# A change to a kernel

A Trainium2 kernel in raw Bass. Each change is traced through the code before it is run; then its result is given, and at the end why.

## The inputs

The reference program's inputs, by name, type and shape:

~~~text
x: float32 [32, 64, 1024]
itok_B_0_15: int32 [32]
L0_cond_weights: float32 [16, 64, 64]
L0_ffn_w: float32 [1024, 1024]
L0_ffn_b: float32 [1024]
L1_cond_weights: float32 [16, 64, 64]
L1_ffn_q_weight: int32 [1024, 1024]
L1_ffn_q_scale: float32 [16384]
L1_ffn_bias: float32 [1024]
L1_ffn_lora_A: float32 [8, 1024]
L1_ffn_lora_B: float32 [1024, 8]
~~~

## The kernel

This version passes the check below.

~~~python
from contextlib import ExitStack
import numpy as np
import concourse.bass as bass
from concourse import mybir
F32 = mybir.dt.float32
F32R = mybir.dt.float32r
I32 = mybir.dt.int32
ALU = mybir.AluOpType
ACT = mybir.ActivationFunctionType
P = 128
BANK = 512
THRESHOLD = 0.05
LORA_SCALING = 32.0 / 8.0
NF4_LEVELS = [-1.0, -0.6961928009986877, -0.5250730514526367, -0.39491748809814453,
              -0.28444138169288635, -0.18477343022823334, -0.09105003625154495, 0.0,
              0.07958029955625534, 0.16093020141124725, 0.24611230194568634, 0.33791524171829224,
              0.44070982933044434, 0.5626170039176941, 0.7229568362236023, 1.0]
NF4_ZERO = 7
def line_through(a, level_a, b, level_b):
    f = np.float32
    want = (f(level_a), f(level_b))
    def near(v):
        up = down = f(v)
        yield up
        for _ in range(200):
            up, down = np.nextafter(up, f(9)), np.nextafter(down, f(-9))
            yield up
            yield down
    for slope in near((float(level_b) - float(level_a)) / (b - a)):
        for offset in near(float(level_a) - a * float(slope)):
            if all(f(q * float(slope) + float(offset)) == w for q, w in zip((a, b), want)):
                return float(slope), float(offset)
    raise ValueError("no such line")
def nf4_lines():
    f = np.float32
    lv = [f(x) for x in NF4_LEVELS]
    z = NF4_ZERO
    def first_line(a, b):
        want = abs(lv[a]), abs(lv[b])
        middle = (float(want[1]) - float(want[0])) / (b - a)
        for i in range(-8, 9):
            slope = f(middle + i * float(np.spacing(f(abs(middle)))))
            offset = f(-a * float(slope))
            add = f(float(want[0]) - (a * float(slope) + float(offset)))
            if all(f(f(q * float(slope) + float(offset)) + add) == w for q, w in zip((a, b), want)):
                return (float(slope), float(offset)), float(add)
        raise ValueError("no such line")
    sides = []
    for way in (1, -1):
        line, add = first_line(z + way, z + 2 * way)
        lines = [line]
        for k in (3, 5, 7):
            a, b = z + way * k, z + way * (k + 1)
            lines.append(line_through(a, abs(lv[a]), b, abs(lv[b])) if b >= 0 else (-0.5, 1.0))
        sides.append((lines, add))
    for q in range(16):
        value = []
        for lines, add in sides:
            first, *others = (f(q * float(f(s)) + float(f(o))) for s, o in lines)
            value.append(max(f(first + f(add)), *others, f(0)))
        assert value[0] - value[1] == lv[q], q
    return sides
def build(nc, x, itok, mix0, w0, b0, mix1, q_weight, q_scale, b1, lora_a, lora_b, out):
    B, C, T = x.shape
    NCOND = mix0.shape[0]
    G = q_scale.shape[0] * 64 // T // T * (T // 64)
    R = lora_a.shape[0]
    NT = B * C // P
    KB = T // P
    NH = T // BANK
    HB = KB // NH
    ND = KB * NH
    GH = G // NH
    NL = 4
    NC = NL - 1
    LR = 2
    SP = 4
    QS = 3
    NM = 4
    LAST = 2 * NT - 1
    F = 4
    XS = 4
    WARM = 10
    SB = NT
    NP = NT // 2
    assert C * 2 == P and NH == 2 and ND == NT and G == 16 and R == 8
    sides = nf4_lines()
    x_v = x.rearrange("(t s) c f -> t (s c) f", s=2)
    out_v = out.rearrange("(t s) c f -> t (s c) f", s=2)
    w0_v = w0.rearrange("(k p) o -> k p o", p=P)
    q_v = q_weight.rearrange("(h o p) (k i) -> h k p o i", h=NH, p=P, i=P)
    scale_v = q_scale.rearrange("(o p g) -> p o g", p=P, g=G)
    lora_b_v = lora_b.rearrange("(o p) r -> p o r", p=P)
    BOTH = ((0, 1, 4, 6), (2, 4, 6))
    SIGNED = tuple(tuple(k for k in range(KB) if k not in both) for both in BOTH)
    ABS = ((2, 3, 0, 1, 5, 4, 7, 6), (0, 1, 3, 2, 5, 4, 7, 6))
    B11, B21, B22, B12, T1, T2, T3, T4 = range(8)
    PIECES = [(j + HB * (r // 2), (0, 1, 1, 0)[r]) for j in range(HB) for r in range(4)]
    BLOCK = (B11, B12, B22, B21)
    A12, A11, S1, S2, S3, S4, A22 = range(7)
    PRODUCTS = ((A11, B11, 0), (A12, B21, 1), (S1, T1, 2), (S2, T2, 3), (S3, T3, 0), (S4, B22, 1),
                (A22, T4, 2))
    NPR = len(PRODUCTS)
    U, V = range(2)
    TAKES = ((0, 0, 0), (1, 0, 0), (3, U, None), (2, V, None), (4, 1, 0), (4, 1, 1), (5, 0, 1), (6, 1, 0))
    NTK = len(TAKES)
    SUMS = ((U, 1, 0), (V, 1, 1), (V, 0, 1))
    W_ORDER = [(B11, 1), (B21, 1), (B22, 1), (T1, 1), (B11, 0), (B21, 0), (B22, 0), (T1, 0),
               (T2, 0), (T2, 1), (T3, 0), (T3, 1)]
    NW = len(W_ORDER) + 2
    SPLIT = ([(c, j) for c in (T1, T2, T3) for j in range(HB - 1)] + [(c, HB - 1) for c in (T1, T2, T3)]
             + [(T4, j) for j in range(HB)])
    NTS = 4
    SPLIT_BY = {NH * NT - 3: 0, NH * NT - 2: 4, NH * NT - 1: 9, NH * NT: 10}
    LATE = (12, 13, 14, 15, 16)
    def share(total, m):
        m = min(m, NH * NT - 3)
        whole = 3 * NH * F + 10 * (NH * (NT - F) - 3)
        return total * (3 * min(m, NH * F) + 10 * max(0, m - NH * F)) // whole
    def lines_by(m):
        done = share(2 * NC * ND, m)
        if done == 0:
            return 0
        d, c = divmod(done - 1, 2 * NC)
        sign, j = divmod(c, NC)
        return max(share(2 * NL * ND, m), 2 * NL * d + NL * sign + j + 2)
    def ready_in(d):
        return next(m for m in range(NH * NT) if share(2 * NC * ND, m + 1) >= 2 * NC * (d + 1))
    def turned_in(d):
        return max(NH * F, ready_in(d) + 2)
    def blocks_before(d):
        return sum(BLOCK[e % 4] != B12 for e in range(d))
    def bank_of(q):
        if q >= NH * NT:
            return q % F
        return q % F if q < 2 * F else (q - 2 * F) % 3
    def had_bank(q):
        return max((p for p in range(q) if bank_of(p) == bank_of(q)), default=-1)
    with ExitStack() as ctx:
        def sb(name, shape, dt, until=ctx):
            return until.enter_context(nc.sbuf_tensor(name, shape, dt))
        def ps(name, shape):
            return ctx.enter_context(nc.psum_tensor(name, shape, F32))
        def sem(name):
            return ctx.enter_context(nc.semaphore(name))
        tok = sb("tok", [1, B], I32)
        b_raw = sb("b_raw", [P, KB, R], F32)
        X = sb("X", [P, XS, T], F32)
        hh = sb("hh", [P, 2, KB, P], F32R)
        hl = sb("hl", [P, 2, KB, P], F32R)
        ys = sb("ys", [P, F, BANK], F32)
        col_scale = sb("col_scale", [P, T], F32)
        bias = sb("bias", [P, T], F32)
        mix = sb("mix", [P, NM, P], F32)
        loraA = sb("loraA", [P, T], F32R)
        loraB = sb("loraB", [P, T], F32R)
        scales = sb("scales", [P, KB, G], F32)
        ident = sb("ident", [P, P], F32)
        ones = sb("ones", [P, P], F32)
        q_raw = sb("q_raw", [P, QS, HB, P], I32)
        side_p = sb("side_p", [P, SP, BANK], F32)
        side_n = sb("side_n", [P, BANK], F32)
        with ExitStack() as first_use:
            T0 = sb("T0", [P, NH, KB, BANK], F32R, first_use)
        side_S1 = sb("side_S1", [P, 2, BANK], F32R)
        plain_sums = sb("plain_sums", [P, KB - 2, BANK], F32)
        W_T4 = sb("W_T4", [P, 2, HB, BANK], F32R)
        with ExitStack() as first_use:
            x_first = sb("x_first", [P, F, T], F32, first_use)
        with ExitStack() as second_use:
            W01_sums = sb("W01_sums", [P, NW, 2, BANK], F32, second_use)
        W01 = sb("W01", [P, NW, 2, BANK], F32R)
        with ExitStack() as first_use:
            w_in = sb("w_in", [P, KB, T], F32, first_use)
            h23 = sb("h23", [P, 2, 2, KB, P], F32R, first_use)
            a_in = sb("a_in", [P, T], F32, first_use)
            b_wide = sb("b_wide", [P, KB, P], F32, first_use)
        with ExitStack() as second_use:
            W23_sums = sb("W23_sums", [P, NW, 2, BANK], F32, second_use)
        W23 = sb("W23", [P, NW, 2, BANK], F32R)
        def w1(part, c, j):
            if c == T4:
                return W_T4[:, part, j, :]
            return (W01, W23)[j // 2][:, W_ORDER.index((c, j % 2)), part, :]
        def w_raw(k, n):
            return w_in[:, k, n * BANK:(n + 1) * BANK]
        a_raw = a_in[:, :]
        def high(g):
            if g in (2, 3):
                return h23[:, 0, g - 2, :, :]
            return hh[:, g % 2, :, :]
        def low(g):
            if g in (2, 3):
                return h23[:, 1, g - 2, :, :]
            return hl[:, g % 2, :, :]
        def x_of(g):
            if g < F:
                return x_first[:, g, :]
            return X[:, g % XS, :]
        def half(g, n):
            return x_of(g)[:, n * BANK:(n + 1) * BANK]
        def side(o, part):
            places = {A12: (0, 0), A11: (0, 1), S2: (1, 0), S3: (1, 1)}
            if o in places:
                buf, h = places[o]
                return (hh, hl)[part][:, buf, h * HB:(h + 1) * HB, :]
            if o == S1:
                at = side_S1[:, part, :]
            else:
                at = (W01 if o == S4 else W23)[:, NW - 2, part, :]
            return at.rearrange("p (b c) -> p b c", b=HB)
        def plain(i):
            return plain_sums[:, i, :]
        xT = ps("xT", [P, NH, HB, P])
        acc = ps("acc", [P, F, BANK])
        spare = ps("spare", [P, 2, BANK])
        wT = acc[:, 3, :].rearrange("p (b c) -> p b c", b=HB)
        wT_flat = acc[:, 3, :]
        def turned(g, h):
            if g in (1, 3):
                return acc[:, 2 + h, :].rearrange("p (b c) -> p b c", b=HB)
            if g >= SB and g % 2:
                return spare[:, h, :].rearrange("p (b c) -> p b c", b=HB)
            return xT[:, h, :, :]
        def turned_flat(g, h):
            return turned(g, h).rearrange("p b c -> p (b c)")
        def flat(h):
            return xT[:, h, :, :].rearrange("p b c -> p (b c)")
        s_tok = sem("s_tok")
        s_x0 = [sem(f"s_x0{t}") for t in range(F)]
        s_xin = [sem(f"s_xin{k}") for k in range(XS)]
        s_spill = [sem(f"s_spill{t}") for t in range(F)]
        s_left = [sem(f"s_left{k}") for k in range(XS)]
        s_win = [sem(f"s_win{i}") for i in range(NH * KB)]
        s_mix = [sem(f"s_mix{k}") for k in range(NM)]
        s_b0 = sem("s_b0")
        s_b1 = sem("s_b1")
        s_scales = sem("s_scales")
        s_ain = sem("s_ain")
        s_bin = sem("s_bin")
        s_qin = [sem(f"s_qin{k}") for k in range(QS)]
        s_zero = sem("s_zero")
        s_ident = sem("s_ident")
        s_fill = sem("s_fill")
        s_xT = sem("s_xT")
        s_hh = sem("s_hh")
        s_hl = sem("s_hl")
        s_acc = sem("s_acc")
        s_ys = sem("s_ys")
        s_xb = sem("s_xb")
        s_res0 = sem("s_res0")
        s_take = sem("s_take")
        s_p1 = sem("s_p1")
        s_sum2 = sem("s_sum2")
        s_prod = sem("s_prod")
        s_c21 = sem("s_c21")
        s_S = sem("s_S")
        s_sideh = sem("s_sideh")
        s_Al = sem("s_Al")
        s_Sl = sem("s_Sl")
        s_abs = sem("s_abs")
        s_sign = sem("s_sign")
        s_neg = sem("s_neg")
        s_T0 = sem("s_T0")
        s_sum = sem("s_sum")
        s_colsum = sem("s_colsum")
        s_colscale = sem("s_colscale")
        s_ah = sem("s_ah")
        s_al = sem("s_al")
        s_b4 = sem("s_b4")
        s_bT = sem("s_bT")
        s_loraB = sem("s_loraB")
        s_line = sem("s_line")
        s_max = sem("s_max")
        s_lev = sem("s_lev")
        s_wn = sem("s_wn")
        s_wT = sem("s_wT")
        s_Wh = sem("s_Wh")
        s_Wl = sem("s_Wl")
        s_asis = sem("s_asis")
        s_made = sem("s_made")
        s_Th = sem("s_Th")
        s_Tl = sem("s_Tl")
        def need(eng, s, v):
            if v > 0:
                eng.wait_ge(s, v)
        def bank_free(eng, q):
            left = had_bank(q)
            need(eng, s_ys, left + 1)
        def tile_done(eng, t):
            eng.wait_ge(s_res0, F + t + 1 if t < F else NH * (t + 1))
        def as_is(c, j):
            if c == T4:
                return (W01_sums, W23_sums)[j // 2][:, NW - 1, j % 2, :]
            return (W01_sums, W23_sums)[j // 2][:, W_ORDER.index((c, j % 2)), 1, :]
        def sum_of(i):
            return ys[:, (i + 1) % 3, :]
        def arrived(eng, g):
            if g < F:
                eng.wait_ge(s_x0[g], 16)
            else:
                eng.wait_ge(s_xin[g % XS], 16 * (g // XS))
        def left_count(g):
            return 16 * (g // XS + (1 if g >= SB + 2 * (NP - 1) else 0))
        def taken(p, a):
            return NTK * p + a + 1
        def load_condition(eng, g, s):
            table = mix1 if g >= NT else mix0
            c = eng.value_load(tok[0:1, 2 * (g % NT) + s:2 * (g % NT) + s + 1],
                               min_val=0, max_val=NCOND - 1)
            eng.dma_start(mix[s * C:(s + 1) * C, g % NM, s * C:(s + 1) * C],
                          table[bass.ds(c, 1)].rearrange("a c d -> c (a d)")
                          ).then_inc(s_mix[g % NM], 16)
        def load_weights(eng, k, n):
            eng.dma_start(w_raw(k, n), w0_v[k][:, n * BANK:(n + 1) * BANK]).then_inc(s_win[n * KB + k], 16)
        def last_of(tile, n=None):
            return max(a for a in range(NTK) if TAKES[a][1] == tile and TAKES[a][2] is not None
                       and n in (None, TAKES[a][2]))
        block = ctx.enter_context(nc.Block())
        @block.sync
        def _(sp):
            def load_x(g):
                if g < F:
                    sp.dma_start(x_of(g), x_v[g]).then_inc(s_x0[g], 16)
                    return
                if g // XS > 1:
                    sp.wait_ge(s_left[g % XS], left_count(g - XS))
                src = out_v[g - NT] if g >= NT else x_v[g]
                sp.dma_start(x_of(g), src).then_inc(s_xin[g % XS], 16)
            def load_mix(g):
                need(sp, s_xT, NH * (g - NM + 1))
                for s in range(2):
                    load_condition(sp, g, s)
            def load_q(d):
                k, n = PIECES[d]
                need(sp, s_line, 2 * NL * (d - QS + 1))
                sp.dma_start(q_raw[:, d % QS, :, :], q_v[n, k]).then_inc(s_qin[d % QS], 16)
            def spill(t):
                tile_done(sp, t)
                sp.dma_start(out_v[t], x_of(t)).then_inc(s_spill[t] if t < F else s_left[t % XS], 16)
            def store(p, tile):
                g = SB + 2 * p + tile
                sp.wait_ge(s_take, taken(p, last_of(tile)))
                sp.dma_start(out_v[g - NT], x_of(g)).then_inc(s_left[g % XS], 16)
            def store_half(p, tile, n):
                g = SB + 2 * p + tile
                sp.wait_ge(s_take, taken(p, last_of(tile, n)))
                sp.dma_start(out_v[g - NT][:, n * BANK:(n + 1) * BANK], half(g, n)
                             ).then_inc(s_left[g % XS], 16)
            sp.dma_start(tok[:, :], itok.rearrange("(a b) -> a b", a=1)).then_inc(s_tok, 16)
            load_x(0)
            load_x(1)
            sp.wait_ge(s_tok, 16)
            sp.wait_ge(s_fill, 1)
            load_condition(sp, 0, 0)
            load_condition(sp, 1, 0)
            load_x(2)
            load_condition(sp, 2, 0)
            load_weights(sp, 1, 0)
            load_weights(sp, 3, 0)
            load_condition(sp, 3, 0)
            load_weights(sp, 4, 0)
            load_x(3)
            load_condition(sp, 3, 1)
            load_weights(sp, 5, 0)
            load_weights(sp, 6, 0)
            load_weights(sp, 7, 0)
            for k in range(KB):
                load_weights(sp, k, 1)
            sp.dma_start(bias[:, :], b0.rearrange("(a f) -> a f", a=1).to_broadcast([P, T])
                         ).then_inc(s_b0, 16)
            sp.wait_ge(s_fill, 4)
            for r in range(4):
                sp.dma_start(a_raw[32 * r:32 * r + R, :], lora_a).then_inc(s_ain, 16)
            load_q(0)
            load_q(1)
            sp.dma_start(scales[:, :, :], scale_v).then_inc(s_scales, 16)
            load_mix(4)
            load_mix(5)
            load_x(4)
            load_x(5)
            load_mix(6)
            load_x(6)
            load_x(7)
            load_q(2)
            for g in range(F, NT):
                load_mix(g + 3)
                for d in range(3, ND):
                    if d > 3 and ready_in(d - 3) // NH == g or d == 3 and g == F:
                        load_q(d)
                if g == F:
                    for t in range(F):
                        spill(t)
                else:
                    if g == NT - 1:
                        sp.wait_ge(s_xb, NT)
                        sp.dma_start(bias[:, :], b1.rearrange("(a f) -> a f", a=1).to_broadcast([P, T])
                                     ).then_inc(s_b1, 16)
                    spill(g - 1)
                    load_x(g + 3)
            load_mix(SB + 3)
            for p in range(NP):
                if p == 0:
                    spill(NT - 1)
                    load_x(SB + 3)
                else:
                    if p + 1 < NP:
                        load_mix(SB + 2 * p + 2)
                        load_mix(SB + 2 * p + 3)
                    store(p - 1, 1)
                    if p + 1 < NP:
                        load_x(SB + 2 * p + 2)
                        load_x(SB + 2 * p + 3)
                if p + 1 < NP:
                    store(p, 0)
            for tile, n in ((0, 0), (1, 1), (0, 1), (1, 0)):
                store_half(NP - 1, tile, n)
            for t in range(F):
                sp.wait_ge(s_spill[t], 16)
            for k in range(XS):
                g = max(g for g in range(F, LAST + 1) if g % XS == k)
                sp.wait_ge(s_left[k], left_count(g))
        @block.gpsimd
        def _(pool):
            def add_bias(g):
                arrived(pool, g)
                pool.wait_ge(s_b1 if g >= NT else s_b0, 16)
                pool.wait_ge(s_xT, NH * (g + 1))
                pool.tensor_tensor(x_of(g), x_of(g), bias[:, :], ALU.add
                                   ).then_inc(s_xb, 1)
            def result_half(q):
                t, n = q % F, q // F
                pool.wait_ge(s_xb, t + 1)
                pool.wait_ge(s_ys, q + 1)
                pool.tensor_tensor(half(t, n), half(t, n), ys[:, t, :], ALU.add).then_inc(s_res0, 1)
            def result(g):
                pool.wait_ge(s_xb, g + 1)
                pool.wait_ge(s_ys, NH * (g + 1))
                at = NH * g % F
                pool.tensor_tensor(x_of(g), x_of(g),
                                   ys[:, at:at + NH, :].rearrange("p a f -> p (a f)"), ALU.add
                                   ).then_inc(s_res0, NH)
            def sums(n, start, stop):
                cols = slice(n * BANK, (n + 1) * BANK)
                for j in range(start, stop):
                    pool.wait_ge(s_abs, n * KB + j + 1)
                    if j == 1:
                        pool.tensor_tensor(col_scale[:, cols], w_raw(ABS[n][0], n), w_raw(ABS[n][1], n),
                                           ALU.add).then_inc(s_sum, 1)
                    else:
                        pool.wait_ge(s_sum, n * (KB - 1) + j - 1)
                        pool.tensor_tensor(col_scale[:, cols], col_scale[:, cols],
                                           w_raw(ABS[n][j], n), ALU.add).then_inc(s_sum, 1)
            def weight(d):
                k, n = PIECES[d]
                lev = side_p[:, d % SP, :]
                pool.wait_ge(s_max, 2 * NC * (d + 1))
                pool.tensor_tensor(lev, lev, side_n[:, :], ALU.subtract).then_inc(s_lev, 1)
                pool.wait_ge(s_lev, d + 1)
                sc = scales[:, n * HB:(n + 1) * HB, 2 * k:2 * k + 2].unsqueeze(3).to_broadcast(
                    [P, HB, 2, P // 2])
                lev4 = lev.rearrange("p (o g i) -> p o g i", o=HB, g=2)
                pool.tensor_tensor(lev4, lev4, sc, ALU.mult).then_inc(s_wn, 1)
            def weights_of(m):
                for d in range(ND):
                    if ready_in(d) == m:
                        weight(d)
            def low_side(p, i):
                o = (S1, S2, S3, S4)[i - 1]
                pool.wait_ge(s_sideh, NPR * p + o + 1)
                pool.tensor_tensor(side(o, 1).rearrange("p b c -> p (b c)"), plain(i),
                                   side(o, 0).rearrange("p b c -> p (b c)").bitcast(F32), ALU.subtract
                                   ).then_inc(s_Sl, 1)
            def add_sum(p, i):
                which, tile, n = SUMS[i]
                pool.wait_ge(s_xb, SB + 2 * p + tile + 1)
                pool.wait_ge(s_take, taken(p, 2 + which))
                t = half(SB + 2 * p + tile, n)
                pool.tensor_tensor(t, t, sum_of(which), ALU.add).then_inc(s_sum2, 1)
            pool.memset(ident[:, :], 0.0).then_inc(s_zero, 1)
            pool.wait_ge(s_zero, 1)
            pool.affine_select(out=ident[:, :], in_=ident[:, :], compare_op=ALU.not_equal, fill=1.0,
                               base=0, pattern=[[-1, P]], channel_multiplier=1).then_inc(s_ident, 1)
            sums(0, 1, KB)
            sums(1, 1, KB)
            add_bias(0)
            result_half(0)
            add_bias(1)
            result_half(1)
            pool.wait_ge(s_scales, 16)
            add_bias(2)
            result_half(2)
            for m in range(NH * F - 3):
                weights_of(m)
            add_bias(3)
            result_half(3)
            result_half(F)
            add_bias(F)
            result_half(F + 1)
            for m in range(NH * F - 3, NH * F + 1):
                weights_of(m)
            result_half(F + 2)
            for g in range(F, SB):
                if g == F:
                    result_half(F + 3)
                else:
                    result(g - 1)
                if g > F:
                    weights_of(NH * g)
                add_bias(g + 1)
                weights_of(NH * g + 1)
            for i in range(1, 5):
                low_side(0, i)
            result(NT - 1)
            add_bias(SB + 1)
            for p in range(NP):
                for i in range(len(SUMS)):
                    add_sum(p, i)
                if p + 1 < NP:
                    add_bias(SB + 2 * p + 2)
                    low_side(p + 1, 1)
                    low_side(p + 1, 2)
                    add_bias(SB + 2 * p + 3)
                    low_side(p + 1, 3)
                    low_side(p + 1, 4)
        @block.scalar
        def _(act):
            def high_x(g, h):
                act.wait_ge(s_xT, NH * g + h + 1)
                if g >= F and h == 0:
                    act.wait_ge(s_acc, F + g - 3 if g < F + 2 else NH * (g - 1))
                act.activation(high(g)[:, h * HB:(h + 1) * HB, :], turned(g, h), ACT.Copy
                               ).then_inc(s_hh, 1)
            def signs(n, k):
                i = n * KB + k
                act.wait_ge(s_win[i], 16)
                need(act, s_T0, i - 1)
                act.activation(spare[:, i % 2, :], w_raw(k, n), ACT.Sign).then_inc(s_sign, 1)
                act.wait_ge(s_sign, n * len(SIGNED[0]) + SIGNED[n].index(k) + 1)
            def absolute(n, k):
                if k in BOTH[n]:
                    act.wait_ge(s_T0, n * KB + k + 1)
                act.activation(w_raw(k, n), w_raw(k, n), ACT.Abs).then_inc(s_abs, 1)
            def colscale(n):
                act.wait_ge(s_colsum, n + 1)
                act.activation(col_scale[:, n * BANK:(n + 1) * BANK], flat(n), ACT.Copy,
                               scale=1.0 / T).then_inc(s_colscale, 1)
            def lines(start, stop):
                for u in range(start, stop):
                    d, number = divmod(u, 2 * NL)
                    sign, j = divmod(number, NL)
                    slope, offset = sides[sign][0][j]
                    if number == 0:
                        act.wait_ge(s_qin[d % QS], 16 * (d // QS + 1))
                    if j == 0 and sign == 0:
                        need(act, s_wT, d - SP + 1)
                        dst = side_p[:, d % SP, :]
                    elif j == 0:
                        need(act, s_lev, d)
                        dst = side_n[:, :]
                    else:
                        c = NC * sign + j - 1
                        need(act, s_max, 2 * NC * d + c - LR + 1)
                        if d == 0:
                            act.wait_ge(s_T0, NH * KB)
                        dst = spare[:, c % LR, :]
                    act.activation(dst, q_raw[:, d % QS, :, :].rearrange("p o i -> p (o i)"), ACT.Copy,
                                   scale=slope, bias=offset).then_inc(s_line, 1)
            def high_w(d):
                act.wait_ge(s_wT, d + 1)
                if d == 0:
                    act.wait_ge(s_acc, NH * F)
                if d == 4:
                    for t in range(F):
                        act.wait_ge(s_spill[t], 16)
                act.activation(w1(0, BLOCK[d % 4], d // 4), wT_flat, ACT.Copy).then_inc(s_Wh, 1)
            def keep_block(d):
                j, r = divmod(d, 4)
                act.wait_ge(s_wT, d + 1)
                act.activation(as_is((T2, T3)[r], j), wT_flat, ACT.Copy).then_inc(s_asis, 1)
            def high_sums(start, stop):
                for u in range(start, stop):
                    c, j = SPLIT[u]
                    act.wait_ge(s_made, NTS * j + (4 if c == T4 else 3))
                    if u == SPLIT.index((T4, 0)):
                        act.wait_ge(s_acc, NH * NT)
                    act.activation(w1(0, c, j), as_is(c, j), ACT.Copy).then_inc(s_Th, 1)
            def high_A(p, o, h):
                g = SB + 2 * p + (o == A22)
                act.wait_ge(s_xT, NH * g + h + 1)
                if p == 0:
                    act.wait_ge(s_acc, NH * (SB - 1))
                else:
                    act.wait_ge(s_prod, NPR * (p - 1) + o + 1)
                act.activation(side(o, 0), turned(g, h), ACT.Copy).then_inc(s_sideh, 1)
            def copy_A21(p):
                act.wait_ge(s_xT, NH * (SB + 2 * p + 1) + 1)
                if p == 0:
                    act.wait_ge(s_acc, NH * NT - 1)
                else:
                    act.wait_ge(s_S, 4 * p)
                act.activation(plain(0), turned_flat(SB + 2 * p + 1, 0), ACT.Copy).then_inc(s_c21, 1)
            def high_S(p, i):
                o = (S1, S2, S3, S4)[i - 1]
                act.wait_ge(s_S, 4 * p + i)
                if p == 0:
                    act.wait_ge(s_acc, NH * SB)
                else:
                    act.wait_ge(s_prod, NPR * (p - 1) + o + 1)
                act.activation(side(o, 0).rearrange("p b c -> p (b c)"), plain(i), ACT.Copy
                               ).then_inc(s_sideh, 1)
            def copy_product(p):
                act.wait_ge(s_prod, NPR * p + 1)
                if p == 0:
                    act.wait_ge(s_res0, NH * (NT - 1))
                else:
                    act.wait_ge(s_take, taken(p - 1, 2))
                act.activation(sum_of(2), acc[:, PRODUCTS[0][2], :], ACT.Copy).then_inc(s_p1, 1)
            def left_A(p):
                high_A(p, A12, 1)
                high_A(p, A11, 0)
            def left_S(p):
                copy_A21(p)
                for i in range(1, 5):
                    high_S(p, i)
                high_A(p, A22, 1)
            act.preload_act_table(ACT.Sign)
            act.wait_ge(s_tok, 16)
            act.wait_ge(s_fill, 1)
            load_condition(act, 0, 1)
            load_weights(act, 0, 0)
            load_condition(act, 1, 1)
            load_weights(act, 2, 0)
            load_condition(act, 2, 1)
            high_x(0, 0)
            high_x(0, 1)
            signs(0, 2)
            absolute(0, 2)
            signs(0, 3)
            absolute(0, 3)
            high_x(1, 0)
            high_x(1, 1)
            absolute(0, 0)
            absolute(0, 1)
            high_x(2, 0)
            high_x(2, 1)
            signs(0, 5)
            absolute(0, 5)
            absolute(0, 4)
            signs(0, 7)
            absolute(0, 7)
            high_x(3, 0)
            high_x(3, 1)
            absolute(0, 6)
            act.dma_start(b_raw[:, :, :], lora_b_v).then_inc(s_bin, 16)
            signs(1, 0)
            absolute(1, 0)
            signs(1, 1)
            absolute(1, 1)
            signs(1, 3)
            absolute(1, 3)
            absolute(1, 2)
            colscale(0)
            signs(1, 5)
            absolute(1, 5)
            absolute(1, 4)
            signs(1, 7)
            absolute(1, 7)
            absolute(1, 6)
            act.wait_ge(s_ain, 64)
            act.activation(loraA[:, :], a_raw, ACT.Copy).then_inc(s_ah, 1)
            for g in range(SB):
                if g == 1:
                    colscale(1)
                if g == 2:
                    for h in range(NH):
                        act.wait_ge(s_bT, h + 1)
                        act.activation(loraB[:, h * BANK:(h + 1) * BANK], flat(h), ACT.Copy
                                       ).then_inc(s_loraB, 1)
                for m in (NH * g, NH * g + 1):
                    for d in range(ND):
                        if turned_in(d) == m - 1:
                            if d % 4 < 2:
                                keep_block(d)
                            if BLOCK[d % 4] != B12:
                                high_w(d)
                    if F <= g < SB - 1 and m % NH == 0:
                        high_x(g + 1, 0)
                        high_x(g + 1, 1)
                    elif m == NH * SB - 2:
                        left_A(0)
                    lines(lines_by(m), lines_by(m + 1))
                    if m + 1 in SPLIT_BY and m in SPLIT_BY:
                        if m == NH * NT - 1:
                            copy_A21(0)
                            high_S(0, 1)
                        high_sums(SPLIT_BY[m], SPLIT_BY[m + 1])
                    if m == NH * F - 2:
                        high_x(F, 0)
                        high_x(F, 1)
            for i in range(2, 5):
                high_S(0, i)
            high_sums(SPLIT_BY[NH * NT], LATE[0])
            high_A(0, A22, 1)
            high_sums(LATE[0], LATE[-1])
            for p in range(NP):
                copy_product(p)
                if p + 1 < NP:
                    left_A(p + 1)
                    left_S(p + 1)
        @block.vector
        def _(dve):
            def low_x(g, h):
                dve.wait_ge(s_hh, NH * g + h + 1)
                blocks = slice(h * HB, (h + 1) * HB)
                dve.tensor_tensor(low(g)[:, blocks, :], turned(g, h),
                                  high(g)[:, blocks, :].bitcast(F32), ALU.subtract
                                  ).then_inc(s_hl, 1)
            def ternary(n, k):
                i = n * KB + k
                if k in SIGNED[n]:
                    dve.wait_ge(s_abs, n * KB + ABS[n].index(k) + 1)
                else:
                    dve.wait_ge(s_win[i], 16)
                    need(dve, s_T0, i - 1)
                    dve.tensor_scalar(spare[:, i % 2, :], w_raw(k, n), -THRESHOLD, None, ALU.is_le
                                      ).then_inc(s_neg, 1)
                    dve.wait_ge(s_neg, n * len(BOTH[0]) + BOTH[n].index(k) + 1)
                dve.scalar_tensor_tensor(T0[:, n, k, :], w_raw(k, n), THRESHOLD, spare[:, i % 2, :],
                                         ALU.is_ge, ALU.mult if k in SIGNED[n] else ALU.subtract
                                         ).then_inc(s_T0, 1)
            def leave_y(q):
                n = q // F if q < 2 * F else q % NH
                dve.wait_ge(s_acc, q + 1)
                dve.wait_ge(s_colscale, n + 1)
                need(dve, s_res0, q - F + 1)
                dve.tensor_tensor(ys[:, q % F, :], acc[:, bank_of(q), :],
                                  col_scale[:, n * BANK:(n + 1) * BANK], ALU.mult).then_inc(s_ys, 1)
            def maxima(start, stop):
                for v in range(start, stop):
                    d, c = divmod(v, 2 * NC)
                    sign, j = divmod(c, NC)
                    dst = side_n[:, :] if sign else side_p[:, d % SP, :]
                    dve.wait_ge(s_line, 2 * NL * d + NL * sign + j + 2)
                    if j > 0:
                        dve.wait_ge(s_max, v)
                    if j == 0:
                        ins = dve.scalar_tensor_tensor(dst, dst, sides[sign][1], spare[:, c % LR, :],
                                                       ALU.add, ALU.max)
                    elif j == 1:
                        ins = dve.scalar_tensor_tensor(dst, dst, 0.0, spare[:, c % LR, :],
                                                       ALU.max, ALU.max)
                    else:
                        ins = dve.tensor_tensor(dst, dst, spare[:, c % LR, :], ALU.max)
                    ins.then_inc(s_max, 1)
            def low_w(d):
                at = (BLOCK[d % 4], d // 4)
                dve.wait_ge(s_Wh, blocks_before(d) + 1)
                dve.tensor_tensor(w1(1, *at), wT_flat, w1(0, *at).bitcast(F32), ALU.subtract
                                  ).then_inc(s_Wl, 1)
            def sums_with(d):
                j, r = divmod(d, 4)
                if r == 1:
                    dve.wait_ge(s_asis, 2 * j + 2)
                    dve.tensor_tensor(as_is(T1, j), wT_flat, as_is(T2, j), ALU.subtract).then_inc(s_made, 1)
                elif r == 2:
                    dve.tensor_tensor(as_is(T3, j), wT_flat, as_is(T3, j), ALU.subtract).then_inc(s_made, 1)
                    dve.wait_ge(s_made, NTS * j + 1)
                    dve.tensor_tensor(as_is(T2, j), wT_flat, as_is(T1, j), ALU.subtract).then_inc(s_made, 1)
                elif r == 3:
                    dve.wait_ge(s_made, NTS * j + 3)
                    dve.tensor_tensor(as_is(T4, j), wT_flat, as_is(T2, j), ALU.subtract).then_inc(s_made, 1)
            def low_sums(start, stop):
                for u in range(start, stop):
                    c, j = SPLIT[u]
                    dve.wait_ge(s_Th, u + 1)
                    dve.tensor_tensor(w1(1, c, j), as_is(c, j), w1(0, c, j).bitcast(F32), ALU.subtract
                                      ).then_inc(s_Tl, 1)
            def low_A(p, o, h):
                g = SB + 2 * p + (o == A22)
                dve.wait_ge(s_sideh, NPR * p + o + 1)
                dve.tensor_tensor(side(o, 1), turned(g, h), side(o, 0).bitcast(F32), ALU.subtract
                                  ).then_inc(s_Al, 1)
            def sum_S(p, i):
                g = SB + 2 * p
                if p > 0:
                    dve.wait_ge(s_Sl, 4 * (p - 1) + i)
                if i == 1:
                    dve.wait_ge(s_c21, p + 1)
                    dve.wait_ge(s_xT, NH * (g + 2))
                    ins = dve.tensor_tensor(plain(1), turned_flat(g + 1, 1), plain(0), ALU.add)
                if i == 2:
                    dve.wait_ge(s_S, 4 * p + 1)
                    ins = dve.tensor_tensor(plain(2), plain(1), turned_flat(g, 0), ALU.subtract)
                if i == 3:
                    ins = dve.tensor_tensor(plain(3), turned_flat(g, 0), plain(0), ALU.subtract)
                if i == 4:
                    dve.wait_ge(s_S, 4 * p + 2)
                    ins = dve.tensor_tensor(plain(4), turned_flat(g, 1), plain(2), ALU.subtract)
                ins.then_inc(s_S, 1)
            def take(p, a):
                i, tile, n = TAKES[a]
                dve.wait_ge(s_prod, NPR * p + i + 1)
                bank = acc[:, PRODUCTS[i][2], :]
                if i == 0:
                    dve.wait_ge(s_p1, p + 1)
                if n is None:
                    if p == 0:
                        dve.wait_ge(s_res0, NH * (NT - 1 if tile == U else NT))
                    else:
                        dve.wait_ge(s_sum2, len(SUMS) * (p - 1) + (1 if tile == U else 3))
                    if tile == V:
                        dve.wait_ge(s_take, taken(p, 2))
                    dve.tensor_tensor(sum_of(tile), bank, sum_of(2 if tile == U else U), ALU.add
                                      ).then_inc(s_take, 1)
                    return
                dve.wait_ge(s_xb, SB + 2 * p + tile + 1)
                earlier = [b for b in range(a) if TAKES[b][1:] == (tile, n)]
                if earlier:
                    dve.wait_ge(s_take, taken(p, earlier[-1]))
                summed = [b for b in range(len(SUMS)) if SUMS[b][1:] == (tile, n)]
                if summed:
                    dve.wait_ge(s_sum2, len(SUMS) * p + summed[0] + 1)
                t = half(SB + 2 * p + tile, n)
                dve.tensor_tensor(t, t, bank, ALU.add).then_inc(s_take, 1)
            for where, value in ((mix[:, :, :], 0.0), (b_wide[:, :, :], 0.0), (ones[:, :], 1.0),
                                 (a_raw, 0.0)):
                dve.memset(where, value).then_inc(s_fill, 1)
            ternary(0, 0)
            low_x(0, 0)
            low_x(0, 1)
            ternary(0, 1)
            ternary(0, 2)
            ternary(0, 3)
            low_x(1, 0)
            low_x(1, 1)
            ternary(0, 4)
            low_x(2, 0)
            ternary(0, 5)
            low_x(2, 1)
            ternary(0, 6)
            ternary(0, 7)
            low_x(3, 0)
            low_x(3, 1)
            for k in range(4):
                ternary(1, k)
            leave_y(0)
            leave_y(1)
            for k in range(4, KB):
                ternary(1, k)
            dve.wait_ge(s_bin, 16)
            dve.wait_ge(s_fill, 2)
            dve.tensor_scalar(b_raw[:, :, :], b_raw[:, :, :], LORA_SCALING, None, ALU.mult
                              ).then_inc(s_b4, 1)
            dve.wait_ge(s_b4, 1)
            for c in (0, 64):
                dve.tensor_copy(b_wide[:, :, c:c + R].bitcast(F32R), b_raw[:, :, :]).then_inc(s_b4, 1)
            dve.wait_ge(s_b4, 3)
            for c in (32, 96):
                dve.tensor_tensor(b_wide[:, :, c:c + R], b_raw[:, :, :], b_wide[:, :, 0:R],
                                  ALU.subtract).then_inc(s_b4, 1)
            dve.wait_ge(s_ah, 1)
            dve.tensor_tensor(loraA[64:P, :], a_raw[64:P, :], loraA[64:P, :].bitcast(F32),
                              ALU.subtract).then_inc(s_al, 1)
            leave_y(2)
            per = 2 * NC * ND
            for g in range(SB):
                for m in (NH * g, NH * g + 1):
                    if g >= F:
                        leave_y(m - 1)
                    for d in range(ND):
                        if turned_in(d) == m - 1:
                            if BLOCK[d % 4] != B12:
                                low_w(d)
                            sums_with(d)
                    if F <= g < SB - 1 and m % NH == 0:
                        low_x(g + 1, 0)
                        low_x(g + 1, 1)
                    elif m == NH * SB - 2:
                        low_A(0, A12, 1)
                        low_A(0, A11, 0)
                    maxima(share(per, m), share(per, m + 1))
                    if m == NH * SB - 1:
                        for i in range(1, 5):
                            sum_S(0, i)
                    if m + 1 in SPLIT_BY and m in SPLIT_BY:
                        low_sums(SPLIT_BY[m], SPLIT_BY[m + 1])
                    if m == NH * F - 2:
                        low_x(F, 0)
                        low_x(F, 1)
                    if g < F and m % NH == 0:
                        leave_y(F - 1 + g)
            leave_y(NH * SB - 1)
            low_sums(SPLIT_BY[NH * NT], LATE[0])
            low_A(0, A22, 1)
            for p in range(NP):
                for a in range(NTK):
                    if p == 0 and a + 1 < len(LATE):
                        low_sums(LATE[a], LATE[a + 1])
                    take(p, a)
                    if p + 1 < NP and a == 5:
                        low_A(p + 1, A12, 1)
                        low_A(p + 1, A11, 0)
                    if p + 1 < NP and a == 6:
                        for i in range(1, 5):
                            sum_S(p + 1, i)
                if p + 1 < NP:
                    low_A(p + 1, A22, 1)
        @block.tensor
        def _(pe):
            def mixed(g):
                pe.wait_ge(s_mix[g % NM], 32 * (g // NM + 1))
                arrived(pe, g)
                if g == 2 or g == 3:
                    pe.wait_ge(s_hl, NH * (g - 1))
                elif g == F:
                    pe.wait_ge(s_loraB, NH)
                elif F < g <= SB:
                    pe.wait_ge(s_hl, NH * g)
                elif g == SB + 1:
                    pe.wait_ge(s_max, 2 * NC * ND)
                elif g > SB + 1:
                    p = (g - SB) // 2 - 1
                    pe.wait_ge(s_S, 4 * (p + 1))
                    pe.wait_ge(s_Al, 3 * p + (3 if g % 2 else 2))
                for k in range(KB):
                    mm = pe.matmul(turned(g, k // HB)[:, k % HB, :], x_of(g)[:, k * P:(k + 1) * P],
                                   mix[:, g % NM, :], start=True, stop=True)
                    if k % HB == HB - 1:
                        mm.then_inc(s_xT, 1)
            def first(g, n, h):
                q = n * F + g
                if h == 0:
                    bank_free(pe, q)
                    if g == 2:
                        pe.wait_ge(s_hl, NH * F)
                pe.wait_ge(s_hl, NH * g + h + 1)
                for k in range(h * HB, (h + 1) * HB):
                    pe.wait_ge(s_T0, n * KB + k + 1)
                    for j, a in enumerate((high(g), low(g))):
                        mm = pe.matmul(acc[:, bank_of(q), :], a[:, k, :], T0[:, n, k, :],
                                       start=(k == 0 and j == 0), stop=(k == KB - 1 and j == 1))
                if h == 1:
                    mm.then_inc(s_acc, 1)
            def main(g, n):
                q = NH * g + n
                bank_free(pe, q)
                if n == 0:
                    pe.wait_ge(s_hl, NH * (g + 1))
                for k in range(KB):
                    for j, a in enumerate((high(g), low(g))):
                        mm = pe.matmul(acc[:, bank_of(q), :], a[:, k, :], T0[:, n, k, :],
                                       start=(k == 0 and j == 0), stop=(k == KB - 1 and j == 1))
                mm.then_inc(s_acc, 1)
            def left_ready(p, o):
                if o in (A12, A11, A22):
                    pe.wait_ge(s_Al, 3 * p + {A12: 1, A11: 2, A22: 3}[o])
                else:
                    pe.wait_ge(s_Sl, 4 * p + {S1: 1, S2: 2, S3: 3, S4: 4}[o])
            def right_ready(c):
                if c in (T1, T2, T3, T4):
                    pe.wait_ge(s_Tl, SPLIT.index((c, HB - 1)) + 1)
                else:
                    pe.wait_ge(s_Wl, blocks_before(ND - 4 + BLOCK.index(c)) + 1)
            def bank_left(p, i):
                bank = PRODUCTS[i][2]
                had = [k for k in range(NPR) if PRODUCTS[k][2] == bank]
                before = [k for k in had if k < i]
                if before:
                    pe.wait_ge(s_take, taken(p, max(a for a in range(NTK) if TAKES[a][0] == before[-1])))
                elif p > 0:
                    pe.wait_ge(s_take, taken(p - 1, max(a for a in range(NTK) if TAKES[a][0] == had[-1])))
                elif bank == 3:
                    pe.wait_ge(s_made, NTS * HB)
                else:
                    pe.wait_ge(s_ys, max(q for q in range(NH * NT) if bank_of(q) == bank) + 1)
            def product(p, i):
                o, c, bank = PRODUCTS[i]
                bank_left(p, i)
                left_ready(p, o)
                if p == 0:
                    right_ready(c)
                terms = [(side(o, 0), 0), (side(o, 1), 0), (side(o, 0), 1)]
                for k in range(HB):
                    for j, (a, part) in enumerate(terms):
                        mm = pe.matmul(acc[:, bank, :], a[:, k, :], w1(part, c, k),
                                       start=(k == 0 and j == 0),
                                       stop=(k == HB - 1 and j == len(terms) - 1))
                mm.then_inc(s_prod, 1)
            def column_sums(n):
                pe.wait_ge(s_sum, (n + 1) * (KB - 1))
                pe.wait_ge(s_fill, 3)
                pe.wait_ge(s_hl, NH * 3)
                pe.matmul(flat(n), ones[:, :], col_scale[:, n * BANK:(n + 1) * BANK],
                          start=True, stop=True).then_inc(s_colsum, 1)
            def turn_b():
                pe.wait_ge(s_ident, 1)
                pe.wait_ge(s_b4, 5)
                pe.wait_ge(s_colscale, NH)
                for o in range(KB):
                    mm = pe.transpose(xT[:, o // HB, o % HB, :], b_wide[:, o, :], ident[:, :])
                    if o % HB == HB - 1:
                        mm.then_inc(s_bT, 1)
            def turn_w(d):
                k, n = PIECES[d]
                pe.wait_ge(s_wn, d + 1)
                pe.wait_ge(s_ys, NH * F)
                need(pe, s_Wl, blocks_before(d))
                need(pe, s_made, NTS * (d // 4) + (0, 0, 1, 3)[d % 4])
                for j in range(HB):
                    pe.matmul(wT[:, j, :], side_p[:, d % SP, j * P:(j + 1) * P], ident[:, :],
                              is_transpose=True, start=(j == 0), stop=False)
                pe.matmul(wT_flat, loraA[:, k * P:(k + 1) * P], loraB[:, n * BANK:(n + 1) * BANK],
                          start=False, stop=True).then_inc(s_wT, 1)
            pe.wait_ge(s_ident, 1)
            for _ in range(WARM):
                pe.matmul(acc[:, 0, 0:P], ident[:, :], ident[:, :], start=True, stop=True)
            mixed(0)
            mixed(1)
            mixed(2)
            first(0, 0, 0)
            first(1, 0, 0)
            mixed(3)
            first(0, 0, 1)
            first(1, 0, 1)
            column_sums(0)
            first(2, 0, 0)
            first(2, 0, 1)
            first(3, 0, 0)
            first(3, 0, 1)
            first(0, 1, 0)
            first(0, 1, 1)
            first(1, 1, 0)
            column_sums(1)
            first(1, 1, 1)
            first(2, 1, 0)
            turn_b()
            first(2, 1, 1)
            mixed(F)
            first(3, 1, 0)
            first(3, 1, 1)
            pe.wait_ge(s_al, 1)
            for g in range(F, SB):
                mixed(g + 1)
                for n in range(NH):
                    main(g, n)
                    for d in range(ND):
                        if turned_in(d) == NH * g + n:
                            turn_w(d)
                    if g == SB - 1 and n == 0:
                        mixed(SB + 1)
            for p in range(NP):
                for i in range(NPR):
                    product(p, i)
                    if p + 1 < NP and i in (4, 5):
                        mixed(SB + 2 * p + i - 2)
def kernel(**inputs):
    import numpy as _np
    import concourse.bacc as _bacc
    from concourse import mybir as _mybir
    from concourse.bass_utils import run_bass_kernel_spmd as _run
    names = ["x", "itok_B_0_15", "L0_cond_weights", "L0_ffn_w", "L0_ffn_b", "L1_cond_weights",
             "L1_ffn_q_weight", "L1_ffn_q_scale", "L1_ffn_bias", "L1_ffn_lora_A", "L1_ffn_lora_B"]
    nc = _bacc.Bacc("TRN2", target_bir_lowering=False, num_devices=1, dynamic_dma_scratch_size=1024)
    arrays, args = {}, []
    for name in names:
        a = _np.ascontiguousarray(inputs[name])
        arrays[f"in_{name}"] = a
        args.append(nc.dram_tensor(f"in_{name}", a.shape, _mybir.dt.from_np(a.dtype),
                                   kind="ExternalInput").ap())
    shape = arrays["in_x"].shape
    args.append(nc.dram_tensor("out_0", shape, _mybir.dt.float32, kind="ExternalOutput").ap())
    build(nc, *args)
    r = _run(nc, [arrays], core_ids=[0])
    return r.results[0]["out_0"]
~~~

## The check

Each version is built for the chip and then run in the instruction-level simulator with its race detector on. The run must end, and the outputs must be finite and agree with the reference within bounds. A version can fail by a data race, a semaphore race, a deadlock, NaN or inf, wrong values, a read of memory that it has not written, or a refusal by the build. The simulator fills memory that was never written with NaN and refuses most reads of bytes that still belong to an earlier tile.

## Change 1, to the kernel above

~~~diff
--- before.py
+++ after.py
@@ -919,15 +919,33 @@
                     pe.wait_ge(s_hl, NH * g)
                 elif g == SB + 1:
                     pe.wait_ge(s_max, 2 * NC * ND)
-                elif g > SB + 1:
-                    p = (g - SB) // 2 - 1
-                    pe.wait_ge(s_S, 4 * (p + 1))
-                    pe.wait_ge(s_Al, 3 * p + (3 if g % 2 else 2))
                 for k in range(KB):
                     mm = pe.matmul(turned(g, k // HB)[:, k % HB, :], x_of(g)[:, k * P:(k + 1) * P],
                                    mix[:, g % NM, :], start=True, stop=True)
                     if k % HB == HB - 1:
                         mm.then_inc(s_xT, 1)
+            def quarters(g, turn):
+                for k in range(HB):
+                    for s in range(2):
+                        h = s ^ turn
+                        rows = slice(s * C, (s + 1) * C)
+                        for c in range(2):
+                            at = (h * HB + k) * P + c * C
+                            mm = pe.matmul(turned(g, h)[c * C:(c + 1) * C, k, rows],
+                                           x_of(g)[rows, at:at + C], mix[rows, g % NM, rows],
+                                           start=True, stop=True)
+                return mm
+            def mixed_pair(p):
+                u, v = SB + 2 * p, SB + 2 * p + 1
+                for g in (u, v):
+                    pe.wait_ge(s_mix[g % NM], 32 * (g // NM + 1))
+                    arrived(pe, g)
+                pe.wait_ge(s_S, 4 * p)
+                pe.wait_ge(s_Al, 3 * p)
+                quarters(u, 0)
+                quarters(v, 0)
+                quarters(u, 1).then_inc(s_xT, NH)
+                quarters(v, 1).then_inc(s_xT, NH)
             def first(g, n, h):
                 q = n * F + g
                 if h == 0:
@@ -1052,8 +1070,8 @@
             for p in range(NP):
                 for i in range(NPR):
                     product(p, i)
-                    if p + 1 < NP and i in (4, 5):
-                        mixed(SB + 2 * p + i - 2)
+                    if p + 1 < NP and i == 4:
+                        mixed_pair(p + 1)
 def kernel(**inputs):
     import numpy as _np
     import concourse.bacc as _bacc
~~~

### Trace

1. The hunks in order.
- `mixed(g)` loses its `g > SB + 1` branch, which waited on `s_S` and `s_Al`.
- New `quarters(g, turn)` issues 16 matmuls with K=64, M=64, N=64 into `turned(g, h)`, reading `x_of(g)` and the slot `mix[:, g % NM, :]`.
- New `mixed_pair(p)` waits on `s_mix`, `s_xin`, `s_S` and `s_Al`, runs four `quarters`, and raises `s_xT` by 2 twice.
- The product loop calls `mixed_pair(p + 1)` after product 4, in place of `mixed` after products 4 and 5.

2. Who still calls `mixed`? The calls are `mixed(0..3)`, `mixed(F)`, `mixed(g+1)` for g=F..SB-1 (at most SB) and `mixed(SB + 1)`. None has g > SB+1, so the deleted branch was reachable only from the replaced calls.

3. Arithmetic of a quarter. `rows` is the range s*64..s*64+63. The stationary operand is `x_of(g)[rows, at:at+C]` with `at = (h*4+k)*128 + c*64`, and the moving one is `mix[rows, slot, rows]`. The output has 64 partitions (features c*64 onward) and 64 columns (channels of sample s). The old full matmul used a mix that is block diagonal: `load_condition` fills only `[s*C:(s+1)*C, slot, s*C:(s+1)*C]` and the rest is memset to zero. The dropped terms are therefore exact zeros.

4. Coverage. Turn 0 gives (s=0,h=0) and (s=1,h=1); turn 1 gives (s=0,h=1) and (s=1,h=0). With k in 0..3 and c in 0,1, all 32 quarters of g are written exactly once. The last index is h=1, k=3, c=1: at = 7*128+64 = 960, ending at 1024 = T. That fits, since NH=2 and BANK=512.

5. Are the operands legal? Both inputs start at partition 0 or 64 together and the output starts at 0 or 64, giving row tile 64s and column tile 64c, multiples of 32 as the Trainium skill's TensorE page requires. All operands are F32, as in the old call, and the output is fp32 PSUM within one bank. How the builder derives the tile position is not printed; the start partitions determine it unambiguously.

6. Written bits. Each matmul has `start=True, stop=True`. Such a start clears bits over the 2 KiB bank in the written quadrants, but not data. No group here spans two matmuls, so a neighbour's start in the same bank harms nothing.

7. Do two row tiles meet in one bank? The skill's PSUM page warns that different row tiles writing one bank at once collide. Banks for u (even, `xT`): turn 0 has row tile 0 in xT0 and row tile 1 in xT1. For v (odd, >= SB): spare0 and spare1. Then u turn 1 has row tile 0 in xT1 and row tile 1 in xT0. Neighbouring matmuls of different row tiles always use different banks. At u turn 0 to v turn 0, row tile 1 in xT1 is followed by row tile 0 in spare0. At v turn 0 to u turn 1, spare1 is followed by xT1. Between the last u turn 0 write of xT1 (row tile 1) and the first u turn 1 write there (row tile 0) lie v's 16 matmuls; xT0 has still more. The same spacing holds for spare. The TensorE page states that matmuls start and end in program order, with about 4 ns between packed starts. Sixteen intervening matmuls, eight on each row tile, must use the same array tiles, so the earlier write is finished before the later one begins. Products 4 and 5 write acc banks 0 and 1, apart from these.

8. The moved waits. Old u of pair p+1 needed `s_S >= 4(p+1)` and `s_Al >= 3p+2`; old v needed `s_Al >= 3p+3`. The new call with p+1 needs 4(p+1) and 3p+3 before any write. For pair 1 the values are 4 and 3. Readers of xT and spare for the previous pair:
- ACT `high_A` on A12, A11, A22, each before its `low_A` through `s_sideh`;
- ACT `copy_A21`, before `sum_S` through `s_c21`;
- DVE `low_A` (3 increments of `s_Al`) and `sum_S` (4 of `s_S`).

All are covered. For pair 1 the level code's use of `spare` was already drained before `mixed(SB+1)` by `s_max >= 2*NC*ND`.

9. Could the stronger, earlier wait deadlock? `low_A(0, A22, 1)` is issued before the first take. For middle p, `low_A(p, A22, 1)` ends DVE iteration p-1, and its `high_A` waits for `s_prod` 7(p-1)+7, which precedes product (p,0). Nothing there waits for product (p,5).

10. v's input is now needed before product 5. `load_x(SB+3)` follows `spill(NT-1)`, which needs `result(NT-1)` and no product. For middle p, `load_x(SB+2p+3)` needs `store(p-1,1)`, hence take 7 of p-1, hence product (p-1,6), already issued. `store(p,0)`, which needs product (p,5), stands after those loads in SP's order. The mix loads need `s_xT >= NH*(SB+2p)`, supplied by pair p-1. The last call, p+1 = NP-1, has the same chain, so no cycle forms.

11. Semaphore `s_xT`. Before the pair it is NH*u; u's last matmul makes it NH*u+2 and v's makes it NH*u+4. A wait for `NH*g+1` simply passes at +2, after the whole tile. Ordered PE completion means u's increment covers both u turns. An increment of `NH` on one compute instruction has the form already used by `result`. One engine alone raises this semaphore.

12. Inputs overwritten too soon? `add_bias(u)` waits for `NH*(u+1)`, after all of u's reads, and `add_bias(v)` likewise. `load_mix(g+4)` waits for `NH*(g+1)`. While v turn 1 writes spare, ACT may read xT, a different bank; spare's readers wait for more than NH*v, which only v's final increment supplies.

13. Weighing. Arithmetic, reuse, arrivals and progress all close. The riskiest access is the second write of xT1 by row tile 0 after row tile 1, closed by `quarters(v, 0)` between the turns of u and by ordered matmuls. The overwrite of the previous pair closes with `s_S >= 4 * p` and `s_Al >= 3 * p`. Residual doubt lies in the builder's handling of 64x64 fp32 tiles. The forecast is a pass.

Verdict before the run: it passes the check (chance of passing: 83 in 100).

### Result

The version failed with a data race.

~~~text
PsumBankConflict: PSUM bank conflict (core 0): PE WRITE(xT) and the earlier PE WRITE(xT) both use PSUM bank 1, partitions 0-31, and nothing orders them: the earlier instruction is PE instruction #831 and engine PE is only synchronized with PE instructions through #768. PSUM collision: two Tensor Engine matmuls from different row tiles (stationary operands at SBUF partitions 64 and 0, tiling mode 64x64) write the same PSUM bank quadrant (partitions 0-63 and 0-63) without ordering. The PE array runs different row tiles of one tiling mode concurrently; on trn2 this is NRT error 1004 (PSUM_COLLISION) at 4 or more fp32 columns per matmul and silently wrong sums at 1-2 columns.
Prior Instruction I-4408 :  PE Matmult out=[dt.float32@xT_set+960:[[1024, 64], [1, 64]]] in=[dt.float32@mix_set+33088:[[512, 64], [1, 64]], dt.float32@X_set+265088:[[4096, 64], [1, 64]]] start_tensor_calc=True stop_tensor_calc=True tile_size=(64, 64) tile_position=(64, 0) 
Current Instruction I-4426 :  PE Matmult out=[dt.float32@xT_set+512:[[1024, 64], [1, 64]]] in=[dt.float32@mix_set+256:[[512, 64], [1, 64]], dt.float32@X_set+2560:[[4096, 64], [1, 64]]] start_tensor_calc=True stop_tensor_calc=True tile_size=(64, 64) tile_position=(0, 0) 
~~~

## Trying a fix

Step 7 found this spot but trusted issue order. Prior #831, `xT_set+960`, tile position (64, 0), is turn 0 of u; the current write, `xT_set+512`, position (0, 0), opens `quarters(u, 1)`. PE is synchronized only through #768, so a completion wait between turns is needed; `quarters(v, 0)` is none, and v's spare banks repeat the slip.

~~~diff
--- before.py
+++ after.py
@@ -244,4 +244,5 @@
         s_fill = sem("s_fill")
         s_xT = sem("s_xT")
+        s_turn = sem("s_turn")
         s_hh = sem("s_hh")
         s_hl = sem("s_hl")
@@ -944,5 +945,6 @@
                 pe.wait_ge(s_Al, 3 * p)
                 quarters(u, 0)
-                quarters(v, 0)
+                quarters(v, 0).then_inc(s_turn, 1)
+                pe.wait_ge(s_turn, p)
                 quarters(u, 1).then_inc(s_xT, NH)
                 quarters(v, 1).then_inc(s_xT, NH)
~~~

The last matmul of `quarters(v, 0)` raises `s_turn`, and PE waits for it before turn 1, so every turn 0 write of u and v is complete. Calls run from p = 1 to NP - 1, one increment each, so the count is p. The wait needs only matmuls already issued, hence no deadlock. Between pairs, `s_S` and `s_Al` already follow the final `s_xT`. What remains is a fault hidden behind this first report. Chance of passing: 88 in 100.

The patched version passed the check.

The run confirms that a completion wait between the turns clears the reported conflict and that no second fault stands behind it in the simulator; the patched version was not run on a chip. The patch is a cure. Its one wait also holds u's turn 1 until v's turn 0 is complete, though those write different banks, so that overlap is given up. A second wait, with u's own increment, would keep it.

## Why change 1 failed

The rule stands in the message and in the Trainium skill's PSUM page: different row tiles may not access one bank at the same time, and software must synchronize them. Before the change each matmul of `mixed` used all 128 rows, so no two row tiles met in a bank.

Whether a chip would collide across 17 intervening matmuls is unclear and not run. The collision that the skill's PSUM page reports was measured with two TensorE writes from different row tiles of one tiling mode into one bank and quadrant.

The trace in hindsight. Step 7 went wrong. It found the right bank and the right warning, then closed with "Sixteen intervening matmuls, eight on each row tile, must use the same array tiles, so the earlier write is finished before the later one begins."

The TensorE page says matmuls start in order and end in order. Starts in order and ends in order do not by themselves make one matmul end before a later one starts, and the page describes row tiles running concurrently. The printed `mixed_pair` has no wait between its four `quarters` calls. That absence was enough to forecast the race.

Step 13 repeated the closure by naming `quarters(v, 0)` as what separates the turns. Step 7's count of sixteen is right from the last write of bank 1 in `quarters(u, 0)`, the c=1 quarter; the message names the c=0 quarter before it, in partitions 0-63, so 17 matmuls lie between that pair. The reuse and progress counts in steps 8 to 10 hold.

To carry over. When a full-array matmul is split into row tiles, list every pair of writes from different row tiles of one tiling mode to one bank quadrant and require a wait on a completion semaphore or an explicit drain between them. Intervening matmuls on the same queue do not count as that wait.
